# A change to a kernel

A Trainium2 kernel in raw Bass. Each change is traced through the code before it is run; then its result is given, and at the end why.

## The inputs

The reference program's inputs, by name, type and shape:

~~~text
L0_attn_x: float32 [8, 512, 128]
L0_attn_Q_w: float32 [16, 128, 64]
L0_attn_Q_b: float32 [16, 64]
L0_attn_K_w: float32 [16, 128, 64]
L0_attn_K_b: float32 [16, 64]
L0_attn_V_w: float32 [16, 128, 64]
L0_attn_V_b: float32 [16, 64]
L0_attn_O_w: float32 [16, 64, 128]
L0_attn_O_b: float32 [128]
L0_ffn_Wg: float32 [4, 128, 4]
L0_ffn_bg: float32 [4, 4]
L0_ffn_W1: float32 [4, 128, 512]
L0_ffn_b1: float32 [4, 512]
L0_ffn_W2: float32 [4, 512, 128]
L0_ffn_b2: float32 [4, 128]
L0_c: float32 [8, 128]
L0_wmod: float32 [128, 768]
~~~

## The kernel

This version passes the check below. Parts that the changes do not touch are left out, as marked.

~~~python
from contextlib import ExitStack
import concourse.bass as bass
from concourse import mybir
from concourse.alu_op_type import AluOpType as ALU
ACT = mybir.ActivationFunctionType
F32 = mybir.dt.float32
F32R = mybir.dt.float32r
AX_X = mybir.AxisListType.X
P = 128
EPS = 1e-5
NEG = -1.0e30
BIG = 3.0e38
def adaln_block(nc, ins, out):
    x_d, qw_d, qb_d, kw_d, kb_d, vw_d, vb_d, ow_d, ob_d, wg_d, bg_d, w1_d, b1_d, w2_d, b2_d, c_d, wmod_d = ins
    B, S, D = x_d.shape
    H, _, DH = qw_d.shape
    R, _, E = wg_d.shape
    F = w1_d.shape[2]
    TILES = S // P
    PAIRS = H // 2
    FC = F // P
    SCALE = float(DH) ** -0.5
# ... lines 23 to 35 stand in the diff
        [("k", 2, 0)],
        [("q", 3, 0)],
        [("k", 3, 0)],
        [("k", 4, 0), ("q", 4, 0)],
# ... lines 40 to 51 left out
    ORDER = {
        "pe": (
            [("items", 0), ("scores", 0), ("scores", 1), ("turn", 0), ("turn", 1), ("items", 1), ("values", 0),
             ("scores", 2), ("scores", 3), ("turn", 2), ("project", 0)],
            [("items", 0), ("scores", 0), ("scores", 1), ("turn", 0), ("turn", 1), ("items", 1), ("values", 0),
# ... lines 57 to 79 stand in the diff
    def there(b):
        return not isinstance(b, int) or 0 <= b < B
    with ExitStack() as whole:
        def sb(ctx, name, shape, dt=F32):
            return ctx.enter_context(nc.sbuf_tensor(name, shape, dt))
        def sem(name):
            return whole.enter_context(nc.semaphore(name))
        x_sb = sb(whole, "x_sb", [P, B * TILES * D])
        cur_all = sb(whole, "cur_all", [P, B * S])
        w1_raw = sb(whole, "w1_raw", [P, E * F])
# ... lines 90 to 101 stand in the diff
        pool_waited = sem("pool_waited")
        ld_c = sem("ld_c")
        ld_bias = sem("ld_bias")
        ld_wmod = sem("ld_wmod")
        ld_x = [sem(f"ld_x{i}") for i in range(2)]
        ld_w = {n: sem("ld_" + n) for n in ("wq", "wk", "wv", "wo")}
        ld_ffn = sem("ld_ffn")
        w_names = ["wq", "wk", "wv", "wo"]
        w_hi = {"wo": sb(whole, "wo_hi", [P, H * DH], F32R)}
        w_lo = {"wo": sb(whole, "wo_lo", [P, H * DH], F32R)}
# ... lines 112 to 118 stand in the diff
        mv2 = sb(whole, "mv2", [P, TILES, 2])
# ... lines 120 to 135 stand in the diff
            k_lo = [sb(ctx, f"k_lo{i}", [P, S], F32R) for i in range(2)]
            h_f = gated
            h_hi = sb(ctx, "h_hi", [P, S], F32R)
            h_lo = sb(ctx, "h_lo", [P, S], F32R)
            norm1 = sb(ctx, "norm1", [P, TILES * D])
            mask = sb(ctx, "mask", [P, S])
# ... lines 142 to 148 left out
            raw = {n: prob[:, i, 0:H * DH] for i, n in enumerate(w_names)}
            wmod_raw = cur_all[:, 0:6 * D]
            c_sb = cur_all[0:B, 1024:1024 + D]
            c_act = cur_all[0:B, 1152:1152 + D]
# ... lines 153 to 159 stand in the diff
        su_tanh = sem("su_tanh")
        su_dve = sem("su_dve")
        su_pe = sem("su_pe")
        f_const = sem("f_const")
# ... lines 164 to 166 left out
        pe_item = {n: sem("pe_" + n) for n in ("q", "k", "v", "h", "h2")}
        pe_s = sem("pe_s")
        pe_t = sem("pe_t")
        pe_pv = sem("pe_pv")
        pe_o = sem("pe_o")
        pe_yt = sem("pe_yt")
        act_item = {n: sem("act_" + n) for n in ("q", "k", "v", "h")}
        act_exp = sem("act_exp")
# ... lines 175 to 181 stand in the diff
        dve_y = sem("dve_y")
        dve_x1 = sem("dve_x1")
        dve_bn1 = sem("dve_bn1")
        dve_bn2 = sem("dve_bn2")
        dve_ve1 = sem("dve_ve1")
        dve_ve2 = sem("dve_ve2")
        dve_norm1 = sem("dve_norm1")
# ... lines 189 to 195 stand in the diff
        pool_rstd2 = sem("pool_rstd2")
        def after(eng, s, n):
            if not isinstance(n, int) or n > 0:
                eng.wait_ge(s, n)
        def nth(kind, index, b):
            per_row = {"q": PAIRS, "k": PAIRS, "v": 2 * TILES, "h": 1, "h2": 1}[kind]
            return b * per_row + index + 1
        def bank_of(n):
            return ps[n % 2]
        def bank_free(eng, n, b):
            back = n - 2
            while True:
                step, (kind, index, rel) = FLAT[back % len(FLAT)]
                row = b + rel + (back // len(FLAT))
                if there(row):
                    break
# ... lines 212 to 218 stand in the diff
        def items(b, u):
            return [(first[u] + i, kind, index, b + rel)
                    for i, (kind, index, rel) in enumerate(ITEMS[u]) if there(b + rel)]
        def scored(b, u):
            return (b, u + 2) if u + 2 < H else (b + 1, u + 2 - H)
# ... lines 224 to 230 stand in the diff
        ACT_SPLITS, POOL_SPLITS = (0, 1), (2, 3)
        assert E == 4 and PAIRED * ROWS == B and R > 2
        with ExitStack() as ctx:
# ... lines 234 to 237 left out
            cur = [sb(ctx, f"cur{k}", [P, S]) for k in range(ROWS)]
# ... lines 239 to 299 left out
        def _(sp):
            sp.dma_start(c_sb, c_d).then_inc(ld_c, 16)
            xv = x_d.rearrange("b (t p) d -> p (b t) d", p=P)
            xs = x_sb[:, :].rearrange("p (n d) -> p n d", d=D)
            sp.dma_start(xs[:, 0:TILES, :], xv[:, 0:TILES, :]).then_inc(ld_x[0], 16)
            def load_weights(n, d):
                sp.dma_start(raw[n].rearrange("p (h d) -> p h d", d=DH), d.rearrange("h m d -> m h d")).then_inc(ld_w[n], 16)
            load_weights("wq", qw_d)
            load_weights("wk", kw_d)
            sp.dma_start(rows[QB:QB + PAIRS, :], qb_d.rearrange("(n two) d -> n (two d)", two=2)).then_inc(ld_bias, 16)
            sp.dma_start(rows[KB:KB + PAIRS, :], kb_d.rearrange("(n two) d -> n (two d)", two=2)).then_inc(ld_bias, 16)
# ... lines 311 to 317 stand in the diff
            sp.dma_start(xs[:, TILES:, :], xv[:, TILES:, :]).then_inc(ld_x[1], 16)
            sp.dma_start(w1_raw[:, :].rearrange("p (e f) -> p e f", e=E), w1_d.rearrange("e h f -> h e f")).then_inc(ld_ffn, 16)
            sp.dma_start(w2_raw[:, :].rearrange("p (e c h) -> p e c h", e=E, c=FC),
                         w2_d.rearrange("e (c p) h -> p e c h", p=P)).then_inc(ld_ffn, 16)
            sp.dma_start(wg_sb[:, :].rearrange("p (r e) -> p r e", r=R), wg_d.rearrange("r h e -> h r e")).then_inc(ld_ffn, 16)
            for t in range(TILES):
                sp.dma_start(bg_sb[:, :, t, :], bg_d.partition_broadcast(P)).then_inc(ld_ffn, 16)
            out_v = out.rearrange("b (t p) d -> b p t d", p=P)
            def spread(k, q):
                sp.wait_ge(act_cwT, q * ROWS + k + 1)
                sp.dma_start(cw_dram[k], cwT[k][:, :]).then_inc(cw_out, 16)
                sp.wait_ge(cw_out, (q * ROWS + k) * 16 + 16)
                for e in range(E):
                    sp.dma_start(cwb[k][:, e, :], cw_dram[k, e].partition_broadcast(P)).then_inc(cw_in[k][e], 16)
            def store(k, pb):
                row = pb * ROWS + k
                sp.wait_ge(dve_res, row + 1)
                sp.dma_start(out_v[bass.ds(row, 1)].rearrange("b p t d -> p (b t) d"),
                             x_sb[:, bass.ds(row * S, S)].rearrange("p (t d) -> p t d", d=D)).then_inc(stored, 16)
# ... lines 337 to 345 left out
            sp.wait_ge(stored, 16 * B)
        @block.tensor
        def _(pe):
# ... lines 349 to 352 left out
            pe.wait_ge(su_const, 4)
            pe.wait_ge(su_dve, 1)
            nc.tensor.transpose(ps[2][:, 128:128 + B], c_act, ident[0:B, 0:B]).then_inc(su_pe, 1)
            pe.wait_ge(su_dve, 2)
# ... lines 357 to 359 left out
            last.then_inc(su_pe, 1)
            def item(b, n, kind, index, row):
                bank_free(pe, n, b)
                bank = bank_of(n)
                if kind in ("q", "k", "v") and index == 0 and isinstance(row, int) and row == 0:
                    pe.wait_ge(pool_wlo if kind == "v" else dve_wlo, 2 if kind == "k" else 1)
                if kind in ("q", "k"):
# ... lines 367 to 370 left out
                    three(bank[:, :], w_hi[name][:, w], w_lo[name][:, w], h_hi[:, :], h_lo[:, :]).then_inc(pe_item[kind], 1)
                if kind == "v":
                    half, t = divmod(index, TILES)
                    tok, cols = slice(t * P, (t + 1) * P), slice(half * 512, (half + 1) * 512)
                    three(bank[:, :], h_hi[:, tok], h_lo[:, tok], w_hi["wv"][:, cols], w_lo["wv"][:, cols]).then_inc(pe_item[kind], 1)
                if kind in ("h", "h2"):
                    turn_normal(kind, row, bank)
            def scores(b, u, i):
                pair, lo = u // 2, DH * (u % 2)
                half = slice(lo, lo + DH)
                if u % 2 == 0 and i == 0:
                    after(pe, dve_item["q"], nth("q", pair, b))
                    after(pe, dve_item["k"], nth("k", pair, b))
                after(pe, dve_min, (b * H + u) * TILES + i - 1)
# ... lines 385 to 408 stand in the diff
                    last = nc.tensor.transpose(bank[:, z * P:(z + 1) * P], prob[:, u % 4, col:col + P], ident[:, :])
                last.then_inc(pe_t, 1)
            def project(b, pair):
                after(pe, pool_alo, b * PAIRS + pair + 1)
                if pair == 0:
# ... lines 414 to 417 left out
                three(ps[7][:, :], w_hi["wo"][:, w], w_lo["wo"][:, w], att_hi[pair % 2][:, :], att_lo[pair % 2][:, :],
                      start=(pair == 0), stop=(pair == PAIRS - 1)).then_inc(pe_o, 1)
# ... lines 420 to 425 left out
            def turn_normal(kind, row, bank):
# ... lines 427 to 431 left out
                last.then_inc(pe_item[kind], 1)
            def step(b, u):
                if u == AT["add"] and there(b - 1):
                    turn_gated(b - 1)
                todo = items(b, u)
                for part, i in ORDER["pe"][u % 2]:
                    if part == "scores" and there(scored(b, u)[0]):
                        scores(*scored(b, u), i)
# ... lines 440 to 446 stand in the diff
                    if part == "project":
                        if u == AT["project6"] and there(b - 1):
                            project(b - 1, PAIRS - 2)
                        if u == AT["project7"] and there(b - 1):
                            project(b - 1, PAIRS - 1)
                        if u >= 4 and u % 2 == 0 and there(b):
                            project(b, (u - 4) // 2)
# ... lines 454 to 461 stand in the diff
                step(0, u)
            with pe.Fori(1, B - 1) as b:
                for u in range(H):
                    step(b, u)
# ... lines 466 to 471 stand in the diff
                else:
                    pe.wait_ge(pool_clo, q * ROWS + k)
                for t in range(TILES):
                    last = nc.tensor.matmul(ps[6][:, t * E:(t + 1) * E], cur[k][:, t * P:(t + 1) * P],
                                            wg_sb[:, bass.ds(r * E, E)], start=True, stop=True)
                last.then_inc(pe_gate, 1)
            def hidden(n, q):
                k, e = divmod(n, E)
                if isinstance(q, int) and q == 0 and k == 0:
                    pe.wait_ge(dve_clo, 1)
                    if e in ACT_SPLITS:
                        pe.wait_ge(ffn_dve_wlo, ACT_SPLITS.index(e) + 1)
                    else:
                        pe.wait_ge(ffn_pool_wlo, 2 * POOL_SPLITS.index(e) + 1)
                for c in range(FC):
# ... lines 487 to 490 left out
                    nc.tensor.matmul(ps[c][:, :], w1_lo[:, e, w], cur_hi[k][:, :], start=False, stop=True).then_inc(pe_hid, 1)
# ... lines 492 to 499 left out
            def expert(n, q):
                e = n % E
                after(pe, dve_share, q * UNITS + n - 1)
                if isinstance(q, int) and q == 0 and n < E:
                    if e in ACT_SPLITS:
                        pe.wait_ge(ffn_dve_wlo, len(ACT_SPLITS) + ACT_SPLITS.index(e) + 1)
                    else:
                        pe.wait_ge(ffn_pool_wlo, 2 * POOL_SPLITS.index(e) + 2)
# ... lines 508 to 514 left out
            def finish(k, pb):
                pe.wait_ge(dve_fin, pb * ROWS + k + 1)
                after(pe, dve_res, pb * ROWS + k)
                for t in range(TILES):
                    tok = slice(t * P, (t + 1) * P)
                    last = nc.tensor.transpose(ps[7][:, tok], fin[k][:, tok], ident[:, :])
                last.then_inc(pe_fin, 1)
            def body(pb, r, q, first, last):
                opening = first and not there(pb - 1)
# ... lines 524 to 530 stand in the diff
                    if last and n == LAST:
                        finish(0, pb)
                    hidden(n, q)
                    if n == E - 1:
# ... lines 535 to 552 left out
        def _(act):
# ... lines 554 to 556 left out
            def split(name):
                act.wait_ge(ld_w[name], 16)
                nc.scalar.copy(w_hi[name][:, :], raw[name]).then_inc(su_whi, 1)
            split("wq")
            split("wk")
            def item(b, n, kind, index, row):
                bank = bank_of(n)
                if kind in ("q", "k"):
                    act.wait_ge(pe_item[kind], nth(kind, index, row))
# ... lines 566 to 576 stand in the diff
            def exps(b, u, i):
                after(act, dve_min, (b * H + u) * TILES + i + 1)
                if isinstance(b, int) and b == 0 and u < 4 and i == 0:
                    act.wait_ge(dve_wlo if u < 2 else pool_wlo, u % 2 + 1)
# ... lines 581 to 597 stand in the diff
                for part, i in ORDER["act"][u % 2]:
                    if part == "scores" and there(scored(b, u)[0]):
# ... lines 600 to 606 stand in the diff
                            item(b, *what)
            for u in range(8, H_STEP + 1):
                step(-1, u)
            split("wv")
            split("wo")
            act.wait_ge(su_dve, 7)
            for u in range(H_STEP + 1, H):
                step(-1, u)
            for u in range(H):
                step(0, u)
            with act.Fori(1, B - 1) as b:
                for u in range(H):
                    step(b, u)
# ... lines 620 to 625 stand in the diff
                nc.scalar.activation(ps[c][:, :], ps[c][:, :], ACT.Gelu_apprx_tanh,
                                     bias=biasT[:, b1:b1 + 1]).then_inc(act_hid, 1)
            def high(n, q, c):
                act.wait_ge(act_hid, q * (UNITS * FC) + n * FC + c + 1)
                nc.scalar.copy(hid_hi[n % 2][:, c, :], ps[c][:, :]).then_inc(act_hi, 1)
# ... lines 631 to 633 left out
            def copy_weights(n, q):
                act.wait_ge(pe_cwT, q * ROWS + n // E + 1)
                nc.scalar.activation(cwT[n // E][:, :], ps[6][0:E, :], ACT.Identity, scale=0.5).then_inc(act_cwT, 1)
            def load(k, pb):
                if there(pb - 1):
                    act.wait_ge(dve_fin, (pb - 1) * ROWS + k + 1)
                else:
                    act.wait_ge(dve_item["h2"], k + 1)
                nc.scalar.copy(cur[k][:, :], cur_all[:, bass.ds((pb * ROWS + k) * S, S)]).then_inc(act_cur, 1)
# ... lines 643 to 661 left out
            nc.scalar.copy(cur_hi[0][:, :], cur_all[:, 0:S]).then_inc(act_chi, 1)
            act.wait_ge(ld_ffn, 16 * (3 + TILES))
            for e in ACT_SPLITS:
                nc.scalar.copy(w1_hi[:, e, :], w1_raw[:, e * F:(e + 1) * F]).then_inc(ffn_act_whi, 1)
            for e in ACT_SPLITS:
                w = slice(e * FC * D, (e + 1) * FC * D)
                nc.scalar.copy(w2_hi[:, e, :, :], w2_raw[:, w].rearrange("p (c d) -> p c d", d=D)).then_inc(ffn_act_whi, 1)
# ... lines 669 to 671 left out
        def _(dve):
            dve.wait_ge(su_tanh, 1)
            nc.vector.scalar_tensor_tensor(out=c_act, in0=c_tanh, scalar=1.0, in1=c_sb, op0=ALU.add, op1=ALU.mult).then_inc(su_dve, 1)
            def item(b, n, kind, index, row):
                bank = bank_of(n)
                if kind in ("q", "k"):
                    hi, lo, col = (q_hi, q_lo, QB) if kind == "q" else (k_hi, k_lo, KB)
# ... lines 679 to 695 stand in the diff
                    nc.vector.tensor_scalar(h_f[:, :], bank[:, :], modT[:, 1, bass.ds(row, 1)], modT[:, 0, bass.ds(row, 1)],
                                            ALU.mult, ALU.add).then_inc(dve_item["h"], 1)
                if kind == "h2":
                    modulate2(row, bank)
            def minima(b, u, i):
                after(dve, act_exp, (b * H + u - 1) * TILES + i + 1)
                after(dve, pe_s, (b * H + u) * TILES + i + 1)
                dve.sem_inc(dve_waited, 1)
                w = (i + 1) * P
# ... lines 705 to 714 stand in the diff
            def moments(row, stats, mv, ve, s_bn, s_ve):
                dve.sem_inc(dve_waited, 1)
                for t in range(TILES):
                    last = nc.vector.bn_stats(stats[:, t, :], x_sb[:, bass.ds(row * S + t * D, D)])
                last.then_inc(s_bn, 1)
                after(dve, s_bn, row * 2 + 1)
                dve.sem_inc(dve_waited, 1)
# ... lines 722 to 725 left out
                nc.vector.tensor_scalar(ve[:, :], mv[:, :, 1], EPS, None, ALU.add).then_inc(s_ve, 1)
# ... lines 727 to 732 left out
            def gate_attention(row):
                after(dve, pe_o, (row + 1) * PAIRS)
                nc.vector.tensor_scalar(gated[:, :], ps[7][:, :], biasT[:, OB:OB + 1], modT[:, 2, bass.ds(row, 1)],
                                        ALU.add, ALU.mult).then_inc(dve_y, 1)
            def add_attention(row):
                after(dve, pe_yt, row + 1)
                xr = x_sb[:, bass.ds(row * S, S)]
                nc.vector.tensor_tensor(xr, ps[7][:, :], xr, ALU.add).then_inc(dve_x1, 1)
            def modulate2(row, bank):
                after(dve, pe_item["h2"], row + 1)
                nc.vector.tensor_scalar(cur_all[:, bass.ds(row * S, S)], bank[:, :], modT[:, 4, bass.ds(row, 1)],
                                        modT[:, 3, bass.ds(row, 1)], ALU.mult, ALU.add).then_inc(dve_item["h2"], 1)
            def step(b, u):
                if u == AT["gate"] and there(b - 1):
                    gate_attention(b - 1)
                todo = items(b, u)
                if u == AT["add"] and there(b - 1):
                    add_attention(b - 1)
                for part, i in ORDER["dve"][u % 2]:
                    if part == "scores" and there(scored(b, u)[0]):
                        minima(*scored(b, u), i)
                    if part == "turn" and there(b):
                        turned(b, u, i)
                    if part == "items":
                        for what in (todo[1:] if i else todo[:1]):
                            item(b, *what)
                    if part == "inverse" and there(scored_before(b, u)[0]):
                        inverse(*scored_before(b, u))
                if u == AT["moments2"] and there(b - 1):
                    after(dve, dve_x1, b)
                    moments(b - 1, bn2, mv2, ve2, dve_bn2, dve_ve2)
                if u == AT["normal2"] and there(b - 1):
                    normalise(b - 1, norm2, mv2, rstd2, pool_rstd2, dve_norm2)
                if u == AT["moments1"] and there(b + 1):
                    moments(b + 1, bn1, mv1, ve1, dve_bn1, dve_ve1)
                if u == AT["normal1"] and there(b + 1):
                    normalise(b + 1, norm1, mv1, rstd1, pool_rstd1, dve_norm1)
            dve.wait_ge(su_pe, 1)
            nc.vector.tensor_scalar(siluT, ps[2][:, 128:128 + B], 0.5, None, ALU.mult).then_inc(su_dve, 1)
# ... lines 772 to 774 left out
            dve.wait_ge(su_pe, 2)
            nc.vector.tensor_copy(modT[:, :, :], ps[3][:, 0:6 * B].rearrange("p (j b) -> p j b", b=B)).then_inc(su_dve, 1)
            dve.wait_ge(su_dve, 3)
# ... lines 778 to 782 left out
            nc.vector.tensor_scalar(modT[:, 1:5:3, :], modT[:, 1:5:3, :], 1.0, None, ALU.add).then_inc(su_dve, 1)
            dve.wait_ge(su_dve, 4)
            nc.vector.tensor_scalar(ga_pos_v, ga_pos_v, 1.0, None, ALU.subtract)
            nc.vector.tensor_tensor(ga_neg_v, ga_neg_v, g, ALU.max).then_inc(su_dve, 1)
            dve.wait_ge(su_dve, 5)
            nc.vector.scalar_tensor_tensor(out=g, in0=ga_neg_v, scalar=0.25, in1=ga_pos_v, op0=ALU.max, op1=ALU.mult).then_inc(su_dve, 1)
            dve.wait_ge(su_dve, 6)
            for u in range(AT["normal1"] + 1, H_STEP + 1):
                step(-1, u)
            for n, name in enumerate(("wq", "wk")):
# ... lines 793 to 801 stand in the diff
            for u in range(H):
                step(0, u)
            with dve.Fori(1, B - 1) as b:
                for u in range(H):
                    step(b, u)
# ... lines 807 to 812 stand in the diff
                by_e = logit[:, :, :].unsqueeze(3).to_broadcast([P, TILES, E, E])
                dve.wait_ge(pe_gate, q * ROWS + k + 1)
                nc.vector.tensor_tensor(logit[:, :, :], ps[6][:, 0:TILES * E].rearrange("p (t e) -> p t e", e=E),
                                        bg_sb[:, bass.ds(r, 1), :, :].rearrange("p r t e -> p (r t) e"), ALU.add).then_inc(dve_gate, 1)
# ... lines 817 to 823 left out
                nc.vector.tensor_tensor(gt[:, :, :, :], gt[:, :, :, :], eq[:, :, :, :], ALU.add).then_inc(dve_gate, 1)
                dve.wait_ge(dve_gate, base + 5)
                nc.vector.tensor_reduce(rank[:, :, :], gt[:, :, :, :], AX_X, ALU.add).then_inc(dve_gate, 1)
# ... lines 827 to 831 left out
                nc.vector.tensor_reduce(pair_sum[:, :], picked[:, :, :], AX_X, ALU.add).then_inc(dve_gate, 1)
                dve.wait_ge(dve_gate, base + 9)
                nc.vector.scalar_tensor_tensor(out=gap[:, :, :], in0=pair_sum[:, :].unsqueeze(2).to_broadcast([P, TILES, E]),
                                               scalar=-0.5, in1=logit[:, :, :], op0=ALU.mult, op1=ALU.add).then_inc(dve_gate, 1)
            def weights(n, q):
                dve.wait_ge(act_tanh, q * ROWS + n // E + 1)
                nc.vector.scalar_tensor_tensor(out=cw2[:, :, :], in0=th[:, :, :], scalar=1.0, in1=chosen[:, :, :],
                                               op0=ALU.add, op1=ALU.mult).then_inc(dve_gate, 1)
            def low(n, q, c):
                dve.wait_ge(act_hi, q * (UNITS * FC) + n * FC + c + 1)
                nc.vector.tensor_tensor(hid_lo[n % 2][:, c, :], ps[c][:, :], hid_hi[n % 2][:, c, :].bitcast(F32),
                                        ALU.subtract).then_inc(dve_lo, 1)
            def shares(n, q):
# ... lines 845 to 848 left out
                nc.vector.scalar_tensor_tensor(out=share[n % 2][:, :], in0=ps[4 + n % 2][:, :], scalar=biasT[:, B2 + e:B2 + e + 1],
                                               in1=cwb[n // E][:, e, :], op0=ALU.add, op1=ALU.mult).then_inc(dve_share, 1)
# ... lines 851 to 854 left out
            def result(k, pb):
                dve.wait_ge(pe_fin, pb * ROWS + k + 1)
                xr = x_sb[:, bass.ds((pb * ROWS + k) * S, S)]
                nc.vector.tensor_tensor(xr, ps[7][:, :], xr, ALU.add).then_inc(dve_res, 1)
            def body(pb, r, q, first, last):
                opening = first and not there(pb - 1)
                final = last and isinstance(pb, int)
                for n in range(UNITS):
# ... lines 863 to 891 left out
                    if opening and n == 5:
                        modulate2(B - 1, ps[7])
                    if n == E - 1:
                        gates(1, r, q)
                    if n == LAST and not final:
                        gates(0, 0 if last else r + 1, q + 1)
            dve.wait_ge(pe_pv, B * H)
            dve.wait_ge(act_chi, 1)
            nc.vector.tensor_tensor(cur_lo[0][:, :], cur_all[:, 0:S], cur_hi[0][:, :].bitcast(F32), ALU.subtract).then_inc(dve_clo, 1)
            for i, e in enumerate(ACT_SPLITS):
                dve.wait_ge(ffn_act_whi, i + 1)
                nc.vector.tensor_tensor(w1_lo[:, e, :], w1_raw[:, e * F:(e + 1) * F], w1_hi[:, e, :].bitcast(F32),
                                        ALU.subtract).then_inc(ffn_dve_wlo, 1)
            def split_second_weights():
                for i, e in enumerate(ACT_SPLITS):
                    dve.wait_ge(ffn_act_whi, len(ACT_SPLITS) + i + 1)
                    w = slice(e * FC * D, (e + 1) * FC * D)
                    nc.vector.tensor_tensor(w2_lo[:, e, :, :], w2_raw[:, w].rearrange("p (c d) -> p c d", d=D),
                                            w2_hi[:, e, :, :].bitcast(F32), ALU.subtract).then_inc(ffn_dve_wlo, 1)
# ... lines 911 to 918 left out
        def _(pool):
            nc.gpsimd.memset(ident[:, :], 0.0).then_inc(su_const, 1)
            nc.gpsimd.memset(mask[:, :], 0.0).then_inc(su_const, 1)
            nc.gpsimd.memset(minus_half[:, :], -0.5).then_inc(su_const, 1)
            pool.wait_ge(su_const, 3)
            nc.gpsimd.affine_select(out=ident[:, :], in_=ident[:, :], compare_op=ALU.not_equal, fill=1.0, base=0,
                                    pattern=[[-1, P]], channel_multiplier=1).then_inc(su_const, 1)
# ... lines 926 to 935 stand in the diff
                                    pattern=[[1, E], [-1, E]], channel_multiplier=0).then_inc(f_const, 1)
            def root2(row):
                after(pool, dve_ve2, row + 1)
                nc.gpsimd.tensor_tensor(rstd2[:, :], ve2[:, :], minus_half[:, :], ALU.pow).then_inc(pool_rstd2, 1)
            def step(b, u):
# ... lines 941 to 953 stand in the diff
                    nc.gpsimd.tensor_tensor(att_lo[pair % 2][:, :], att[pair % 2][:, :], att_hi[pair % 2][:, :].bitcast(F32),
                                            ALU.subtract).then_inc(pool_alo, 1)
                if u == AT["root2"] and there(b - 1):
                    root2(b - 1)
                if u == AT["root1"] and there(b + 1):
                    after(pool, dve_ve1, b + 2)
                    nc.gpsimd.tensor_tensor(rstd1[:, :], ve1[:, :], minus_half[:, :], ALU.pow).then_inc(pool_rstd1, 1)
                row, head = scored(b, u)
                if there(row):
                    after(pool, dve_rinv, row * H + head + 1)
                    pool.sem_inc(pool_waited, 1)
                    for i in range(TILES):
                        w = slice(P_OFF[i], P_OFF[i + 1])
                        last = nc.gpsimd.tensor_scalar(prob[:, head % 4, w], prob[:, head % 4, w], rinv[:, head % 4, i:i + 1], 1.0,
                                                       ALU.mult, ALU.mult)
                    last.then_inc(pool_prob, 1)
            for u in range(8, H_STEP + 1):
                step(-1, u)
            for n, name in enumerate(("wv", "wo")):
                pool.wait_ge(su_whi, n + 3)
                nc.gpsimd.tensor_tensor(w_lo[name][:, :], raw[name], w_hi[name][:, :].bitcast(F32), ALU.subtract).then_inc(pool_wlo, 1)
            for u in range(H_STEP + 1, H):
                step(-1, u)
            for u in range(H):
                step(0, u)
            with pool.Fori(1, B - 1) as b:
                for u in range(H):
                    step(b, u)
# ... lines 982 to 987 stand in the diff
                pool.wait_ge(pool_chi, q * ROWS + k)
                nc.gpsimd.tensor_tensor(cur_lo[k][:, :], cur[k][:, :], cur_hi[k][:, :].bitcast(F32), ALU.subtract).then_inc(pool_clo, 1)
            def add(n, q):
# ... lines 991 to 993 left out
                nc.gpsimd.tensor_tensor(cur[k][:, :], cur[k][:, :], share[n % 2][:, :], ALU.add).then_inc(pool_cur, 1)
# ... lines 995 to 1016 left out
            def split_weights(raw, hi, lo, count):
                nc.gpsimd.tensor_scalar(hi, raw, 1.0, 1.0, ALU.mult, ALU.mult).then_inc(ffn_pool_whi, 1)
                pool.wait_ge(ffn_pool_whi, count)
                nc.gpsimd.tensor_tensor(lo, raw, hi.bitcast(F32), ALU.subtract).then_inc(ffn_pool_wlo, 1)
# ... lines 1021 to 1046 left out
~~~

## The check

Each version is built for the chip and then run in the instruction-level simulator with its race detector on. The run must end, and the outputs must be finite and agree with the reference within bounds. A version can fail by a data race, a semaphore race, a deadlock, NaN or inf, wrong values, a read of memory that it has not written, or a refusal by the build. The simulator fills memory that was never written with NaN and refuses most reads of bytes that still belong to an earlier tile.

## Change 1, to the kernel above

~~~diff
--- before.py
+++ after.py
@@ -23,13 +23,12 @@
     assert D == P and DH == 64 and S == 512 and TILES == 4 and H == 16 and E == 4
     P_OFF = [P * (i * (i + 1) // 2) for i in range(TILES + 1)]
     P_COLS = P_OFF[TILES]
-    PT_OFF = [0, 512, 1152, 896]
-    PT_DATA3 = 1024
-    PT_COLS = 1408
+    PT_OFF = [0, 512, 896, 1152]
+    PT_COLS = 1280
     CHUNKS = [
         ([(i, 0) for i in range(4)], 0),
         ([(i, 1) for i in range(1, 4)], 512),
-        ([(3, 3), (2, 2), (3, 2)], PT_DATA3),
+        ([(2, 2), (3, 2), (3, 3)], 896),
     ]
     ITEMS = [
         [("q", 2, 0), ("v", 3, 0)],
@@ -57,23 +56,22 @@
              ("scores", 2), ("scores", 3), ("turn", 2), ("project", 0)],
         ),
         "act": (
-            [("items", 0), ("turn", 0), ("items", 1), ("scores", 0), ("turn", 1), ("scores", 1), ("values", 0),
-             ("turn", 2), ("scores", 2), ("scores", 3)],
-            [("items", 0), ("turn", 0), ("items", 1), ("turn", 1), ("scores", 0), ("scores", 1), ("values", 0),
-             ("turn", 2), ("scores", 2), ("scores", 3)],
+            [("items", 0), ("turn", 0), ("items", 1), ("scores", 0), ("scores", 1), ("values", 0), ("scores", 2),
+             ("scores", 3)],
+            [("items", 0), ("turn", 0), ("items", 1), ("scores", 0), ("scores", 1), ("values", 0), ("scores", 2),
+             ("scores", 3)],
         ),
         "dve": (
-            [("scores", 0), ("scores", 1), ("inverse", 0), ("items", 0), ("turn", 0), ("items", 1), ("scores", 2),
-             ("scores", 3), ("turn", 1), ("turn", 2)],
-            [("scores", 0), ("inverse", 0), ("scores", 1), ("items", 0), ("turn", 0), ("items", 1), ("scores", 2),
-             ("scores", 3), ("turn", 1), ("turn", 2)],
+            [("scores", 0), ("scores", 1), ("inverse", 0), ("items", 0), ("turn", 1), ("items", 1), ("scores", 2),
+             ("scores", 3), ("turn", 2)],
+            [("scores", 0), ("inverse", 0), ("scores", 1), ("items", 0), ("turn", 1), ("items", 1), ("scores", 2),
+             ("scores", 3), ("turn", 2)],
         ),
     }
     AT = {
         "project6": 0, "project7": 2, "gate": 3, "add": 4, "moments2": 4,
         "root2": 7, "normal2": 7, "moments1": 8, "root1": 9, "normal1": 10,
     }
-    DVE_V = [0, 2]
     FLAT = [(step, item) for step in range(H) for item in ITEMS[step]]
     assert len(FLAT) % 2 == 0
     H_STEP = next(step for step, item in FLAT if item[0] == "h")
@@ -90,12 +88,13 @@
         w2_raw = sb(whole, "w2_raw", [P, E * FC * D])
         ident = sb(whole, "ident", [P, P])
         modT = sb(whole, "modT", [P, 6, B])
-        biasT = sb(whole, "biasT", [P, 40])
+        biasT = sb(whole, "biasT", [P, 48])
         wg_sb = sb(whole, "wg_sb", [P, R * E])
         bg_sb = sb(whole, "bg_sb", [P, R, TILES, E])
         NB1 = E * FC
         QB, KB, B1, B2, OB = 0, PAIRS, 2 * PAIRS, 2 * PAIRS + NB1, 2 * PAIRS + NB1 + E
-        NROWS = OB + 1
+        VB = OB + 1
+        NROWS = VB + PAIRS
         earlier = sb(whole, "earlier", [P, E, E])
         ps = [whole.enter_context(nc.psum_tensor(f"bank{i}", [P, 512], F32)) for i in range(8)]
         dve_waited = sem("dve_waited")
@@ -112,7 +111,6 @@
         norm2 = sb(whole, "norm2", [P, TILES * D])
         gated = sb(whole, "gated", [P, S])
         att = [sb(whole, f"att{i}", [P, S]) for i in range(2)]
-        att_of_lo = [sb(whole, f"att_of_lo{i}", [P, S]) for i in range(2)]
         att_hi = [sb(whole, f"att_hi{i}", [P, S], F32R) for i in range(2)]
         att_lo = [sb(whole, f"att_lo{i}", [P, S], F32R) for i in range(2)]
         bn2 = sb(whole, "bn2", [P, TILES, 6])
@@ -120,16 +118,14 @@
         ve2 = sb(whole, "ve2", [P, TILES])
         rstd2 = sb(whole, "rstd2", [P, TILES])
         minus_half = sb(whole, "minus_half", [P, TILES])
-        vbT = sb(whole, "vbT", [DH, H])
         with ExitStack() as ctx:
             for n in ("wq", "wk", "wv"):
                 w_hi[n] = sb(ctx, n + "_hi", [P, H * DH], F32R)
                 w_lo[n] = sb(ctx, n + "_lo", [P, H * DH], F32R)
-            v_hl = [sb(ctx, f"v_hl{i}", [P, TILES, H // 2, 2 * DH], F32R) for i in range(2)]
+            v_sb = [sb(ctx, f"v_sb{i}", [P, TILES, H // 2 * DH]) for i in range(2)]
             prob = sb(ctx, "prob", [P, 4, P_COLS])
             neg_s = sb(ctx, "neg_s", [P, P_COLS])
-            pt_hi = [sb(ctx, f"pt_hi{i}", [P, PT_COLS], F32R) for i in range(2)]
-            pt_lo = [sb(ctx, f"pt_lo{i}", [P, PT_COLS], F32R) for i in range(2)]
+            pt = [sb(ctx, f"pt{i}", [P, PT_COLS]) for i in range(4)]
             q_hi = [sb(ctx, f"q_hi{i}", [P, S], F32R) for i in range(2)]
             q_lo = [sb(ctx, f"q_lo{i}", [P, S], F32R) for i in range(2)]
             k_hi = [sb(ctx, f"k_hi{i}", [P, S], F32R) for i in range(2)]
@@ -153,7 +149,6 @@
             c_tanh = cur_all[0:B, 1280:1280 + D]
             siluT = cur_all[:, 1408:1408 + B]
             rows = cur_all[0:NROWS, 1536:1536 + P]
-            vb_rows = cur_all[0:H, 1664:1664 + DH]
             ga_pos = cur_all[:, 1792:1792 + 2 * B]
             ga_neg = cur_all[:, 1856:1856 + 2 * B]
         su_const = sem("su_const")
@@ -175,7 +170,6 @@
         act_pt = sem("act_pt")
         act_att = sem("act_att")
         dve_item = {n: sem("dve_" + n) for n in ("q", "k", "v", "h", "h2")}
-        dve_vhi = sem("dve_vhi")
         dve_min = sem("dve_min")
         dve_pt = sem("dve_pt")
         dve_rinv = sem("dve_rinv")
@@ -189,7 +183,6 @@
         dve_norm2 = sem("dve_norm2")
         pool_hlo = sem("pool_hlo")
         pool_prob = sem("pool_prob")
-        pool_att = sem("pool_att")
         pool_ahi = sem("pool_ahi")
         pool_alo = sem("pool_alo")
         pool_rstd1 = sem("pool_rstd1")
@@ -212,7 +205,7 @@
                 back -= 2
                 if back < -2 * len(FLAT):
                     return
-            after(eng, dve_item[kind], nth(kind, index, row))
+            after(eng, act_item["v"] if kind == "v" else dve_item[kind], nth(kind, index, row))
         first = {}
         for n, (step, item) in enumerate(FLAT):
             first.setdefault(step, n)
@@ -224,7 +217,7 @@
         def scored_before(b, u):
             return (b, u + 1) if u + 1 < H else (b + 1, 0)
         def weighted(b, u):
-            return (b, u - 1) if u else (b - 1, H - 1)
+            return (b, u // 2 - 1) if u >= 2 else (b - 1, PAIRS - 1)
         ROWS = 2
         UNITS = ROWS * E
         PAIRED = B // ROWS
@@ -311,7 +304,7 @@
             sp.dma_start(rows[B1:B1 + NB1, :], b1_d.rearrange("e (c f) -> (e c) f", f=P)).then_inc(ld_bias, 16)
             sp.dma_start(rows[B2:B2 + E, :], b2_d).then_inc(ld_bias, 16)
             sp.dma_start(rows[OB:OB + 1, :], ob_d.rearrange("(a m) -> a m", a=1)).then_inc(ld_bias, 16)
-            sp.dma_start(vb_rows, vb_d).then_inc(ld_bias, 16)
+            sp.dma_start(rows[VB:VB + PAIRS, :], vb_d.rearrange("(n two) d -> n (two d)", two=2)).then_inc(ld_bias, 16)
             load_weights("wv", vw_d)
             sp.dma_start(raw["wo"].rearrange("p (n m) -> p n m", m=D),
                          ow_d.rearrange("(n two) d m -> (two d) n m", two=2)).then_inc(ld_w["wo"], 16)
@@ -385,24 +378,30 @@
                 tok, keys = slice(i * P, (i + 1) * P), slice(0, max(256, (i + 1) * P))
                 three(ps[2 + i % 2][:, keys], q_hi[pair % 2][half, tok], q_lo[pair % 2][half, tok],
                       k_hi[pair % 2][half, keys], k_lo[pair % 2][half, keys]).then_inc(pe_s, 1)
-            def values(b, u):
-                pair = u // 2
-                if u % (H // 2) == 0:
-                    after(pe, dve_item["v"], nth("v", TILES * (u * 2 // H) + TILES - 1, b))
-                after(pe, dve_pt, (b * H + u) * 3 + 3)
-                after(pe, act_att, b * H + u)
-                for j in (0, 1, 2, 3):
-                    width = max(256, S - j * P)
-                    stat = v_hl[u * 2 // H][:, j, u % (H // 2), :]
-                    cols = slice(PT_OFF[j], PT_OFF[j] + width)
-                    for n, part in enumerate((pt_hi, pt_lo)):
-                        last = nc.tensor.matmul(ps[6][:, S - width:S], stat, part[u % 2][:, cols],
-                                                start=(j == 0 and n == 0), stop=(j == 3 and n == 1))
-                last.then_inc(pe_pv, 1)
+            def values(b, pair, part):
+                if part == 0:
+                    if pair % (PAIRS // 2) == 0:
+                        after(pe, act_item["v"], nth("v", TILES * (pair * 2 // PAIRS) + TILES - 1, b))
+                    after(pe, act_pt, (b * PAIRS + pair) * 2 + 2)
+                    after(pe, act_att, b * PAIRS + pair)
+                else:
+                    after(pe, dve_pt, (b * PAIRS + pair) * 4 + 4)
+                for j in ((0,) if part == 0 else (1, 2, 3)):
+                    for h in range(2):
+                        head = pair * 2 + h
+                        v = slice(head % (H // 2) * DH, (head % (H // 2) + 1) * DH)
+                        last = nc.tensor.matmul(ps[6][h * DH:(h + 1) * DH, j * P:S], v_sb[head * 2 // H][:, j, v],
+                                                pt[head % 4][:, PT_OFF[j]:PT_OFF[j] + S - j * P],
+                                                start=(j == 0), stop=(j == 3))
+                if part == 1:
+                    last.then_inc(pe_pv, 1)
             def turn(b, u, c):
                 if c == 0:
                     after(pe, pool_prob, b * H + u + 1)
-                after(pe, dve_pt, (b * H + u) * 3 + c - 1)
+                if c == 2:
+                    after(pe, act_pt, b * H + u + 1)
+                else:
+                    after(pe, dve_pt, (b * H + u) * 2 + c - 1)
                 bank = ps[4 + (u * 3 + c) % 2]
                 for z, (i, j) in enumerate(CHUNKS[c][0]):
                     col = P_OFF[i] + j * P
@@ -440,7 +439,7 @@
                     if part == "turn" and there(b):
                         turn(b, u, i)
                     if part == "values" and there(weighted(b, u)[0]):
-                        values(*weighted(b, u))
+                        values(*weighted(b, u), u % 2)
                     if part == "items":
                         for what in (todo[1:] if i else todo[:1]):
                             item(b, *what)
@@ -454,8 +453,7 @@
             for u in range(8, H_STEP + 1):
                 step(-1, u)
             pe.wait_ge(ld_bias, 16 * 6)
-            nc.tensor.transpose(ps[2][:, 0:NROWS], rows, ident[0:NROWS, 0:NROWS])
-            nc.tensor.transpose(ps[2][0:DH, 64:64 + H], vb_rows, ident[0:H, 0:H]).then_inc(su_pe, 1)
+            nc.tensor.transpose(ps[2][:, 0:NROWS], rows, ident[0:NROWS, 0:NROWS]).then_inc(su_pe, 1)
             for u in range(H_STEP + 1, H):
                 step(-1, u)
             for u in range(H):
@@ -466,6 +464,7 @@
             for u in range(H):
                 step(B - 1, u)
             step(B, 0)
+            step(B, 1)
             def gate(k, r, q):
                 if isinstance(q, int) and q == 0 and k == 0:
                     pe.wait_ge(act_cur, 1)
@@ -524,7 +523,7 @@
                 final = last and isinstance(pb, int)
                 for n in range(UNITS):
                     if opening and n == 0:
-                        pe.wait_ge(act_att, B * H)
+                        pe.wait_ge(act_att, B * PAIRS)
                         gate(0, r, q)
                     if first and n == 3 and there(pb - 1):
                         finish(1, pb - 1)
@@ -566,11 +565,10 @@
                     hi, col = (q_hi, QB) if kind == "q" else (k_hi, KB)
                     nc.scalar.activation(hi[index % 2][:, :], bank[:, :], ACT.Identity,
                                          bias=biasT[:, col + index:col + index + 1]).then_inc(act_item[kind], 1)
-                if kind == "v" and index not in DVE_V:
+                if kind == "v":
                     half, t = divmod(index, TILES)
                     act.wait_ge(pe_item["v"], nth("v", index, row))
-                    nc.scalar.copy(v_hl[half][:, t, :, 0:DH],
-                                   bank[:, :].rearrange("p (h d) -> p h d", d=DH)).then_inc(act_item["v"], 1)
+                    nc.scalar.copy(v_sb[half][:, t, :], bank[:, :]).then_inc(act_item["v"], 1)
                 if kind == "h":
                     act.wait_ge(dve_item["h"], row + 1)
                     nc.scalar.copy(h_hi[:, :], h_f[:, :]).then_inc(act_item["h"], 1)
@@ -581,17 +579,15 @@
                 w = slice(P_OFF[i], P_OFF[i + 1])
                 nc.scalar.activation(prob[:, u % 4, w], neg_s[:, w], ACT.Exp, scale=-1.0,
                                      bias=negmax[:, i:i + 1], accum_out=sums[:, u % 4, i:i + 1]).then_inc(act_exp, 1)
-            def attended(b, u):
-                pair, r = u // 2, DH * (u % 2)
-                after(act, pe_pv, b * H + u + 1)
-                if u % 2 == 0:
-                    after(act, pool_alo, b * PAIRS + pair - 1)
-                nc.scalar.activation(att[pair % 2][r:r + DH, :], ps[6][0:DH, :], ACT.Identity, bias=vbT[:, u:u + 1])
-                nc.scalar.copy(att_of_lo[pair % 2][r:r + DH, :], ps[6][DH:P, :]).then_inc(act_att, 1)
+            def attended(b, pair):
+                after(act, pe_pv, b * PAIRS + pair + 1)
+                after(act, pool_alo, b * PAIRS + pair - 1)
+                nc.scalar.activation(att[pair % 2][:, :], ps[6][:, :], ACT.Identity,
+                                     bias=biasT[:, VB + pair:VB + pair + 1]).then_inc(act_att, 1)
             def turned(b, u, c):
                 after(act, pe_t, (b * H + u) * 3 + c + 1)
                 dst, width = CHUNKS[c][1], len(CHUNKS[c][0]) * P
-                nc.scalar.copy(pt_hi[u % 2][:, dst:dst + width],
+                nc.scalar.copy(pt[u % 4][:, dst:dst + width],
                                ps[4 + (u * 3 + c) % 2][:, 0:width]).then_inc(act_pt, 1)
             def step(b, u):
                 todo = items(b, u)
@@ -600,7 +596,7 @@
                         exps(*scored(b, u), i)
                     if part == "turn" and there(b):
                         turned(b, u, i)
-                    if part == "values" and there(weighted(b, u)[0]):
+                    if part == "values" and u % 2 == 1 and there(weighted(b, u)[0]):
                         attended(*weighted(b, u))
                     if part == "items":
                         for what in (todo[1:] if i else todo[:1]):
@@ -620,6 +616,7 @@
             for u in range(H):
                 step(B - 1, u)
             step(B, 0)
+            step(B, 1)
             def gelu(n, q, c):
                 act.wait_ge(pe_hid, q * (UNITS * FC) + n * FC + c + 1)
                 b1 = B1 + (n % E) * FC + c
@@ -679,17 +676,6 @@
                     dve.wait_ge(act_item[kind], nth(kind, index, row))
                     nc.vector.scalar_tensor_tensor(out=lo[index % 2][:, :], in0=bank[:, :], scalar=biasT[:, col + index:col + index + 1],
                                                    in1=hi[index % 2][:, :].bitcast(F32), op0=ALU.add, op1=ALU.subtract).then_inc(dve_item[kind], 1)
-                if kind == "v":
-                    half, t = divmod(index, TILES)
-                    if index in DVE_V:
-                        dve.wait_ge(pe_item["v"], nth("v", index, row))
-                        nc.vector.tensor_copy(v_hl[half][:, t, :, 0:DH],
-                                              bank[:, :].rearrange("p (h d) -> p h d", d=DH)).then_inc(dve_vhi, 1)
-                        dve.wait_ge(dve_vhi, row * len(DVE_V) + DVE_V.index(index) + 1)
-                    else:
-                        dve.wait_ge(act_item["v"], row * (2 * TILES - len(DVE_V)) + len([i for i in range(index + 1) if i not in DVE_V]))
-                    nc.vector.tensor_tensor(v_hl[half][:, t, :, DH:2 * DH], bank[:, :].rearrange("p (h d) -> p h d", d=DH),
-                                            v_hl[half][:, t, :, 0:DH].bitcast(F32), ALU.subtract).then_inc(dve_item["v"], 1)
                 if kind == "h":
                     dve.wait_ge(pe_item["h"], row + 1)
                     after(dve, pool_hlo, row)
@@ -705,10 +691,11 @@
                 nc.vector.tensor_tensor_reduce(neg_s[:, P_OFF[i]:P_OFF[i + 1]], ps[2 + i % 2][:, 0:w], mask[:, S - w:S],
                                                -SCALE, BIG, ALU.add, ALU.min, negmax[:, i:i + 1]).then_inc(dve_min, 1)
             def turned(b, u, c):
-                after(dve, act_pt, (b * H + u) * 3 + c + 1)
+                after(dve, pe_t, (b * H + u) * 3 + c + 1)
+                dve.sem_inc(dve_waited, 1)
                 dst, width = CHUNKS[c][1], len(CHUNKS[c][0]) * P
-                nc.vector.tensor_tensor(pt_lo[u % 2][:, dst:dst + width], ps[4 + (u * 3 + c) % 2][:, 0:width],
-                                        pt_hi[u % 2][:, dst:dst + width].bitcast(F32), ALU.subtract).then_inc(dve_pt, 1)
+                nc.vector.tensor_copy(pt[u % 4][:, dst:dst + width],
+                                      ps[4 + (u * 3 + c) % 2][:, 0:width]).then_inc(dve_pt, 1)
             def inverse(b, u):
                 after(dve, act_exp, (b * H + u + 1) * TILES)
                 nc.vector.reciprocal(rinv[:, u % 4, :], sums[:, u % 4, :]).then_inc(dve_rinv, 1)
@@ -793,9 +780,8 @@
                 dve.wait_ge(su_whi, n + 1)
                 nc.vector.tensor_tensor(w_lo[name][:, :], raw[name], w_hi[name][:, :].bitcast(F32), ALU.subtract).then_inc(dve_wlo, 1)
             dve.wait_ge(su_pe, 3)
-            nc.vector.tensor_copy(biasT[:, 0:NROWS], ps[2][:, 0:NROWS])
-            nc.vector.tensor_copy(vbT[:, :], ps[2][0:DH, 64:64 + H]).then_inc(su_dve, 1)
-            dve.wait_ge(su_const, 7)
+            nc.vector.tensor_copy(biasT[:, 0:NROWS], ps[2][:, 0:NROWS]).then_inc(su_dve, 1)
+            dve.wait_ge(su_const, 5)
             for u in range(H_STEP + 1, H):
                 step(-1, u)
             dve.wait_ge(ld_x[1], 16)
@@ -807,6 +793,7 @@
             for u in range(H):
                 step(B - 1, u)
             step(B, 0)
+            step(B, 1)
             def gates(k, r, q):
                 base = (q * ROWS + k) * GATE
                 by_j = logit[:, :, :].unsqueeze(2).to_broadcast([P, TILES, E, E])
@@ -926,10 +913,6 @@
             tri = mask[:, S - P:S]
             nc.gpsimd.affine_select(out=tri, in_=tri, compare_op=ALU.is_ge, fill=NEG, base=0,
                                     pattern=[[-1, P]], channel_multiplier=1).then_inc(su_const, 1)
-            for part in (pt_hi, pt_lo):
-                for i in range(2):
-                    last = nc.gpsimd.memset(part[i][:, PT_OFF[3]:PT_DATA3].bitcast(F32), 0.0)
-                last.then_inc(su_const, 1)
             nc.gpsimd.memset(earlier[:, :, :], 1.0).then_inc(f_const, 1)
             pool.wait_ge(f_const, 1)
             nc.gpsimd.affine_select(out=earlier[:, :, :], in_=earlier[:, :, :], compare_op=ALU.is_gt, fill=0.0, base=0,
@@ -941,13 +924,9 @@
                 if u == H_STEP and there(b + 1):
                     pool.wait_ge(act_item["h"], b + 2)
                     nc.gpsimd.tensor_tensor(h_lo[:, :], h_f[:, :], h_hi[:, :].bitcast(F32), ALU.subtract).then_inc(pool_hlo, 1)
-                row, head = weighted(b, u)
-                if there(row) and head % 2 == 1:
-                    pair = head // 2
-                    after(pool, act_att, row * H + head + 1)
-                    nc.gpsimd.tensor_tensor(att[pair % 2][:, :], att[pair % 2][:, :], att_of_lo[pair % 2][:, :],
-                                            ALU.add).then_inc(pool_att, 1)
-                    after(pool, pool_att, row * PAIRS + pair + 1)
+                row, pair = weighted(b, u)
+                if there(row) and u % 2 == 1:
+                    after(pool, act_att, row * PAIRS + pair + 1)
                     pool.sem_inc(pool_waited, 1)
                     nc.gpsimd.tensor_scalar(att_hi[pair % 2][:, :], att[pair % 2][:, :], 1.0, 1.0, ALU.mult, ALU.mult).then_inc(pool_ahi, 1)
                     after(pool, pool_ahi, row * PAIRS + pair + 1)
@@ -982,6 +961,7 @@
             for u in range(H):
                 step(B - 1, u)
             step(B, 0)
+            step(B, 1)
             def split(k, q):
                 pool.sem_inc(pool_waited, 1)
                 nc.gpsimd.tensor_scalar(cur_hi[k][:, :], cur[k][:, :], 1.0, 1.0, ALU.mult, ALU.mult).then_inc(pool_chi, 1)
~~~

### Trace

**1. The diff in its order.**
- `PT_OFF`, `PT_COLS`, `CHUNKS`: packing of the transposed probabilities, 1280 columns.
- `ORDER`: ACT keeps turn 0, DVE keeps turns 1 and 2. `DVE_V` goes.
- `biasT` grows to 48 columns; `VB` and `NROWS` bring the value bias in; `vbT`, `vb_rows` and `att_of_lo` go.
- `v_hl` becomes `v_sb`, plain F32; `pt_hi`/`pt_lo` become four `pt` buffers.
- `dve_vhi` and `pool_att` go. `bank_free` uses `act_item["v"]` for v.
- `weighted` returns a pair. The `vb_d` DMA has a new target.
- PE: `values` by pair and part on `ps[6]`, waits of `turn`, one bias transpose, `step(B, 1)`, `act_att` wait of `B * PAIRS`.
- ACT: v item, `attended`, `turned`, `step(B, 1)`.
- DVE: v branch removed, `turned` copies, `su_const` wait 5, `step(B, 1)`.
- Pool: two memset groups removed, add of halves removed, split once per pair, `step(B, 1)`.

**2. Packing.** Chunk 1 writes (1,1),(2,1),(3,1) at 512..896. Chunk 2 writes (2,2),(3,2),(3,3) at 896, 1024, 1152. `values` reads j=2 at 896 with width 256 and j=3 at 1152 with width 128, ending at 1280. Every column read is written, so the zero padding is not needed. Output columns `j*P:S` match query tiles j..3. Closed.

**3. Bias rows.** `FC` banks `ps[c]` lie below `ps[4]`, so FC is at most 4. With FC=4: B1=16, B2=32, OB=36, VB=37, NROWS=45, within 48 columns, 128 partitions and `rows`. `ld_bias` still gets six DMAs against `16 * 6`. Row n of `vb` holds heads 2n and 2n+1, matching partitions h*64+d of `ps[6]`. `su_pe` and `su_dve` each keep their single increment there. Closed.

**4. `su_const`.** Three memsets, the ident select and the mask select give 5; the two removed groups gave 6 and 7. The DVE wait of 5 is met.

**5. Turn banks.** The bank is `ps[4 + (3u+c) % 2]`, so turn g needs g-2 evacuated.
- c=0 needs (u-1,1) on DVE: `dve_pt` 2(u-1)+1 = 2u-1; the code waits 2u+0-1.
- c=1 needs (u-1,2): 2u; the code waits 2u.
- c=2 needs (u,0) on ACT: `act_pt` u+1, as written.
For u=0 the nonpositive counts are skipped. For u=15, b=1: c=0 waits 2·31-1 = 61, which is turn 1 of global head 30. Closed.

**6. Can `pt[u % 4]` be overwritten while PE still reads it?** Heads 2p and 2p+1 are read at step 2p+2 (part 0) and 2p+3 (part 1). The slots are rewritten at steps 2p+4 and 2p+5, each after a `pe_t` increment from a turn issued behind those matmuls. The Trainium skill's TensorE page says matmuls start and complete in program order. Closed.

**7. Waits of `values`.** Part 0 of pair 0, row 0 waits `act_pt` 2 (heads 0 and 1). Part 1 waits `dve_pt` 4. For pair 7, row 0: 16 and 32. Both agree with one and two increments per head. The `ps[6]` reuse waits `act_att` b*PAIRS+pair, the previous pair's evacuation. `start` at j=0 covers all 512 columns for each 64-partition half; the halves are different quadrants, so by the skill's PSUM page neither `first_mm` clears the other's bits. Closed.

**8. Does a new v tile overwrite `v_sb` too early?** Pair 7 of row b-1 is read at steps 0 and 1 of row b. The printed items of steps 0 to 4 hold only v3, in half 0, so half 1 is not touched there. Half 0 is last read at step 9. The later item list is left out, but `normal1` is at step 10 and the next row's `h` must precede its v items, so those come later than step 9. `bank_free` waits `act_item["v"]`, eight per row, equal to `nth`. Closed.

**9. att chain.** `attended` for pair p runs at step 2p+3 and waits `pool_alo` for pair p-2. Pool splits at the same step. `project(p)` is at step 2p+4 (6 and 7 at steps 0 and 2 of the next row). Overwriting `att_hi` for p follows `pe_pv` of p, which is behind `project(p-2)` at step 2p. Counts are `b * PAIRS + pair + 1` for the pair waited for. No cycle: ACT waits PE part 1, which waits only DVE turns of step u-2 or earlier.

**10. End of attention.** `weighted(B, 0)` and `weighted(B, 1)` both give (B-1, 7), parts 0 and 1. ACT and Pool handle u=1. The final `pe_pv` is 8(B-1)+7+1 = 8B = `B * PAIRS`, and `act_att` reaches the same. The opening wait of PE was changed to `pe.wait_ge(act_att, B * PAIRS)` and is met.

**11. Do all readers of `pe_pv` use the new rate?** The increment is `if part == 1: last.then_inc(pe_pv, 1)`, once per pair. One reader is `attended`, rewritten. The other is printed in the DVE program before the expert phase:
`dve.wait_ge(pe_pv, B * H)`
followed by `dve.wait_ge(act_chi, 1)` and the `cur_lo[0]` subtract. It lies between the DVE hunk at old line 807 and the Pool hunk at 926; neither changes it. It asks for 16B while the printed increments supply 8B. With B=8: 128 asked, 64 reached.

**12. Could something else supply the rest?** Formerly `values` incremented once per head, exactly 16B, so the wait was met by those alone. Some PE lines are left out, but no printed line outside `values` increments `pe_pv`. Even a later PE increment would have to get past `hidden`, whose first unit does `pe.wait_ge(dve_clo, 1)`; `dve_clo` comes from the DVE subtract behind the stuck wait. So DVE stops, PE stops in the first `hidden`, and SP never sees `stored` reach `16 * B`.

**13. Remaining places.** SBUF shrinks (`v_hl` 32 KiB to `v_sb` 16 KiB, `pt` 22528 to 20480 bytes, `att_of_lo` gone). The DVE copy reads PSUM and writes fp32 to SBUF, which is legal. The Pool operands are all SBUF. Nothing there fails earlier.

**14. Weighing.** The attention phase counts out consistently and shows no race. The one stale count, `B * H` on a semaphore that now ends at `B * PAIRS`, is certain on every schedule and stops the kernel at the entry to the expert phase. The forecast is a deadlock.

Verdict before the run: it deadlocks (chance of passing: 3 in 100).

### Result

The version deadlocked.

~~~text
DeadlockException: Deadlock detected!
simulate(): machine quiescent with 18 timeline(s) still parked — deadlock:
  core 0 I-11199: parked on SemWait { wait: SyncWait { sync_type: semaphore, id: 176, ant_name: Some("dve_share"), wait_mode: sem_ge_imm, wait_value: Some(1), wait_reg: None }, receive_overhead_ns: 35 }
  core 0 I-2820: parked on SemWait { wait: SyncWait { sync_type: semaphore, id: 181, ant_name: Some("dve_clo"), wait_mode: sem_ge_imm, wait_value: Some(1), wait_reg: None }, receive_overhead_ns: 12 }
  core 0 I-6095: parked on SemWait { wait: SyncWait { sync_type: semaphore, id: 163, ant_name: Some("pe_hid"), wait_mode: sem_ge_imm, wait_value: Some(1), wait_reg: None }, receive_overhead_ns: 8 }
[cut]
~~~

## Trying a fix

Steps 11 and 12 found this fault. The message shows a `dve_clo` wait for 1 parked, which is the wait in `hidden`, with `pe_hid` and `dve_share` waits behind it. The DVE wait `B * H` on `pe_pv` must ask for `B * PAIRS`; the printed list is cut before any `pe_pv` line.

~~~diff
--- before.py
+++ after.py
@@ -883,5 +883,5 @@
                     if n == LAST and not final:
                         gates(0, 0 if last else r + 1, q + 1)
-            dve.wait_ge(pe_pv, B * H)
+            dve.wait_ge(pe_pv, B * PAIRS)
             dve.wait_ge(act_chi, 1)
             nc.vector.tensor_tensor(cur_lo[0][:, :], cur_all[:, 0:S], cur_hi[0][:, :].bitcast(F32), ALU.subtract).then_inc(dve_clo, 1)
~~~

The last `values` part raises `pe_pv` to `B * PAIRS`, so the DVE wait is met exactly when PE has finished reading the attention buffers, and `dve_clo` follows. The patch adds no space and no increment. The remaining risk is a fault in the expert phase or a race in attention that the deadlock hid, such as a left-out line that still counts `pe_pv` or `act_att` per head. The attention counts agree, so a pass is likely. Chance of passing: 82 in 100.

The patched version passed the check.

The patched version passed the check, so the wait for `B * PAIRS` is met; that `B * PAIRS` is the count of the last increment comes from step 10. The version was not run on a chip. The patch cures the fault and gives up nothing of the change. The forecast's "exactly when PE has finished reading the attention buffers" is false. The last `pe_pv` increment follows the last value matmuls, but `project` for that pair waits for `pool_alo`, which comes after it, and only then reads `att_hi` and `att_lo`. The last row's call for pair `PAIRS - 1` is not among the printed lines: `step(B, 0)` and `step(B, 1)` do not reach `AT["project7"]`.

## Why change 1 failed

A wait for at least a count is met only if the increments reach that count. This rule comes from the code's arithmetic: a semaphore that stops at 8B never satisfies a wait for 16B. Before the change `values` incremented `pe_pv` once per head, exactly 16B in all, which met the same line. A chip would hang on it as well; that was not run.

The trace in hindsight. The forecast of a deadlock was right. Step 11 decided it, by looking for every reader of `pe_pv` after its rate had halved; step 12 carried the stall through `dve_clo` into `hidden`. Step 8 rested partly on left-out lines: the later entries of `ITEMS` are not printed, and the order of the next row's v items was inferred from `h` following `normal1` at step 10. Step 3 took FC=4; the input list fixes it, since `L0_ffn_W1` is [4, 128, 512]. The patched version keeps the rest of this change. Within the simulator's check its pass bears out the trace on turn banks, `pt` reuse, `v_sb` reuse, the att chain and the `ps[6]` halves, and no second fault showed.

To carry over. When a change alters how often a semaphore is incremented (here once per pair instead of once per head), recount every wait on it in every engine's program, including waits at phase boundaries that the diff does not touch.
